# Graph network: neighbour means, eight-head attention and output attention over sorted edges

A Trainium2 kernel in raw Bass, and a series of changes to it. Each change is traced through the code, then its result is given.

The edges are counting-sorted twice, by source and by destination: the vector engine makes one mask per node tile, matmuls count and rank the masked edges, and `set_positions` collects the ranks from PSUM. Batches of one-hot matmuls then place index, row and weight fields into sorted chunks of 128 edges, in a ring of two buffers guarded by `col_free`, `col_ready` and `fields_ready`. Layer 0 walks 116 quads of four chunks: the pool queue gathers rows, the scalar engine scales them, matmuls sum them into PSUM groups, and the vector engine adds each group to its node tile. Dense layers and two attention passes follow, with tables written to DRAM and gathered again. All ordering between the engines is by explicit semaphores, several of which start with a credit for the free ring slots.

## The inputs

The reference program's inputs, by name, type and shape:

~~~text
x: float32 [3125, 256]
src: int32 [53125]
dst: int32 [53125]
edge_weight: float32 [53125]
L1_gnn_W_heads: float32 [8, 64, 256]
L1_gnn_b_heads: float32 [8, 64]
L1_gnn_a_heads: float32 [8, 128]
L1_gnn_g_heads: float32 [8, 64]
L1_gnn_beta_heads: float32 [8, 64]
L1_gnn_W_out: float32 [256, 512]
L1_gnn_b_out: float32 [256]
L1_gnn_a_out: float32 [512]
L1_gnn_g_out: float32 [256]
L1_gnn_beta_out: float32 [256]
~~~

## The kernel

This version passes the check below. Parts that the changes do not touch are left out, as marked.

~~~python
import concourse.bass as bass
from concourse import mybir
from contextlib import ExitStack
F32 = mybir.dt.float32
I32 = mybir.dt.int32
BF16 = mybir.dt.bfloat16
FP16 = mybir.dt.float16
U16 = mybir.dt.uint16
ALU = mybir.AluOpType
ACT = mybir.ActivationFunctionType
AX = mybir.AxisListType
P = 128
N = 3125
C = 256
HALF = C // 2
E = 53125
HEADS, D = 8, 64
HD = HEADS * D
T = -(-N // P)
LAST = N - (T - 1) * P
COLS = 420
FULL = E // COLS
TAIL = E - FULL * COLS
GP = 2
GROUPS = (E + T * (GP * P - 1)) // (GP * P)
CHUNKS = GROUPS * GP
QUAD = 4
QUADS = CHUNKS // QUAD
UNROLL = 4
SLOTS = UNROLL * QUAD
TILE_AT = 4
ROUNDS = CHUNKS // SLOTS
W1 = HD + HEADS
W2 = C + 1
BATCH = 10
BATCHES = COLS // BATCH
CODE = 1 << 13
ACT_COLS = (3, 4, 4, 4)
CUT = (0, 14 * SLOTS, CHUNKS)
WIDEST = max(CUT[1], CHUNKS - CUT[1])
SPREAD = 52
RING = 2
FIELDS = 5 * P
SLOT_W = BATCH * (FIELDS + WIDEST) // 2
BLOCK = 5
HEAD_BLOCKS = [range(t, min(T, t + 4)) for t in range(0, T, 4)]
EPS = 1e-5
ALPHA = 0.2
GROUP = GP * P
def tiles_done(groups):
    return sum(1 for t in range(T) if (E + (t + 1) * (GROUP - 1)) // GROUP <= groups)
FIRST = next(q for q in range(QUADS) if tiles_done(2 * q + 2))
BLOCKS = [range(tiles_done(2 * q), tiles_done(2 * q + 2)) for q in range(FIRST, QUADS)]
SUMS0 = 6
HEAD_EARLY = 2
HEAD_AT = [next(q for q in range(QUADS) if tiles_done(2 * q + 2) >= HEAD_BLOCKS[n].stop) + 1 for n in range(HEAD_EARLY)]
assert HEAD_AT[-1] + 6 < QUADS
EARLY = BLOCKS[-3].stop
assert tiles_done(GROUPS) == T and all(1 <= len(b) <= 2 for b in BLOCKS) and len(BLOCKS) < 16
assert CHUNKS % SLOTS == 0 and CHUNKS <= 512 and P * COLS >= E and FULL < P and COLS % BATCH == 0
assert SLOT_W <= 12 * HD and T % BLOCK == 0 and all(c % 2 == 0 for c in CUT)
def build(nc, x, src, dst, edge_weight, W_heads, b_heads, a_heads, g_heads, beta_heads,
          W_out, b_out, a_out, g_out, beta_out, out):
    ctx = ExitStack()
    with ctx:
        def sb(name, shape, dt=F32):
            return ctx.enter_context(nc.sbuf_tensor(name, shape, dt))
        def sem(name):
            return ctx.enter_context(nc.semaphore(name))
        ctx.enter_context(nc.allow_non_contiguous_dma(reason="small weight vectors"))
        bank = [ctx.enter_context(nc.psum_tensor(f"bank{i}", [P, 512], F32)) for i in range(8)]
        turned = [bank[i][:, 0:QUAD * P // 2].bitcast(BF16) for i in range(2)]
        table_a = nc.dram_tensor("table_a", (T * P, HALF), F32, kind="Internal").ap()
        table_b = nc.dram_tensor("table_b", (T * P, HALF), F32, kind="Internal").ap()
        table_1 = nc.dram_tensor("table_1", (T * P, W1), F32, kind="Internal").ap()
        table_2 = nc.dram_tensor("table_2", (T * P, W2), F32, kind="Internal").ap()
# ... lines 77 to 91 left out
        def carve(at, a, b):
            return scratch[:, at:at + a * b].rearrange("p (a b) -> p a b", a=a)
# ... lines 94 to 104 left out
        def row_of(n, width=COLS):
            return scratch2[:, n * COLS:n * COLS + width]
# ... lines 107 to 133 left out
        def pairs(row, dt):
            return given[:, row, :].bitcast(dt).rearrange("p (c two) -> p c two", two=2)
# ... lines 136 to 154 left out
        def ring_field(slot, f, dt=BF16):
            a = (scratch if slot == 0 else sort_ring)[:, f * BATCH * P // 2:(f + 1) * BATCH * P // 2]
            return a.bitcast(dt).rearrange("p (j c) -> p j c", c=P)
        oh_lane = [ring_field(r, 0) for r in range(RING)]
        oh_w = [[ring_field(r, 1), ring_field(r, 2, FP16)] for r in range(RING)]
        oh_row = [ring_field(r, 3, FP16) for r in range(RING)]
        oh_node = [ring_field(r, 4, FP16) for r in range(RING)]
        s_lo = {o: sb(f"s_lo_{o}", [P, CHUNKS]) for o in "SD"}
        s_idx = {o: sb(f"s_idx_{o}", [P, CHUNKS], I32) for o in "SD"}
        s_w = {o: sb(f"s_w_{o}", [P, CHUNKS]) for o in "SD"}
        rdeg = sb("rdeg", [P, T, 1])
        rows_near = sb("rows_near", [P, SLOTS // 2, W1])
        rows_far = given[:, :, :].rearrange("p a c -> p (a c)")[:, 0:SLOTS // 2 * W1].rearrange("p (a c) -> p a c", c=W1)
        rows0 = rows_near[:, :, :].rearrange("p a c -> p (a c)")[:, 0:SLOTS * (HALF + 1)].rearrange("p (a c) -> p a c", c=HALF + 1)
        chunk_rows = rows_near[:, :, :].rearrange("p a c -> p (a c)")[:, SLOTS * (HALF + 1):SLOTS * (HALF + 1) + BATCH * WIDEST // 2]
        oh_chunk = [a.bitcast(BF16).rearrange("p (j c) -> p j c", c=WIDEST) for a in (scratch[:, BATCH * FIELDS // 2:SLOT_W], chunk_rows)]
        def sum0(g):
            return bank[4 + g // 2 % 3][:, g % 2 * (HALF + 1):(g % 2 + 1) * (HALF + 1)]
        def scores1(t):
            return bank[7 if t % 2 else 1][:, 0:2 * HEADS]
        def row_slots(a, n):
            return (rows_near if a < SLOTS // 2 else rows_far)[:, a % (SLOTS // 2):a % (SLOTS // 2) + n, :]
        oh = sb("oh", [P, SLOTS, P])
        oh_flat = oh[:, :, :].rearrange("p a c -> p (a c)")
        wh = oh_flat[:, 0:4 * C].rearrange("p (k c) -> p k c", c=C)
        wo = oh_flat[:, 4 * C:4 * C + 2 * HD].rearrange("p (k c) -> p k c", c=HD)
        z_rings = [rows_near[:, :, :].rearrange("p a c -> p (a c)")[:, 0:4 * HD], rows_near[:, :, :].rearrange("p a c -> p (a c)")[:, 4 * HD:8 * HD],
                   oh_flat[:, 0:4 * HD]]
        def square_of(t):
            if t < HEAD_BLOCKS[HEAD_EARLY].start:
                return square_early[t % 4 // 2][:, t % 2 * HD:(t % 2 + 1) * HD]
            return square[:, t % 8, :]
        def square_frees(t):
            return t - 3 if t < HEAD_BLOCKS[HEAD_EARLY].start else t - 7
        def two_tiles(n, step):
            a = HEAD_BLOCKS[n].start + 2 * step
            return range(a, a + 2)
        def z_block(n, k):
            return z_rings[n % 3][:, k * HD:(k + 1) * HD]
        def exp_block(n, k):
            at = (n % 2 * 4 + k) * HD
            return given[:, :, :].rearrange("p a c -> p (a c)")[:, at:at + HD]
# ... lines 197 to 278 left out
        exp_made = sem("exp_made")
        z_made = sem("z_made")
        centred = sem("centred")
        squared = sem("squared")
        square_used = sem("square_used")
        gained = sem("gained")
        offset_in_psum = sem("offset_in_psum")
        offset_added = sem("offset_added")
        exp_ready = sem("exp_ready")
        z_done = sem("z_done")
        final_ready = sem("final_ready")
        q_out = [sem(f"q_out{i}") for i in range(4)]
        rank_banks = (bank[6:8] + bank[4:6], bank[4:7])
        def batch_after(step):
            return (step + 1) * BATCHES // SPREAD - 1 if step < SPREAD and (step + 1) * BATCHES // SPREAD > step * BATCHES // SPREAD else None
        def part_beside(phase, step):
            if phase == 0 and step >= CUT[1] // QUAD:
                return 2, "D", 0, batch_after(step - CUT[1] // QUAD)
            return (1, "S", 1, batch_after(step)) if phase == 0 else (3, "D", 1, batch_after(step))
        def tile_numbers(engine, o, at, n):
            return nc.values_load_multi_w_load_instructions(
                group_tile[o][0:1, bass.ds(at, n)], engines=[engine], min_val=0, max_val=T - 1,
                skip_runtime_bounds_check_because="clamped to T - 1 when made")[1]
        block = ctx.enter_context(nc.Block())
        @block.sync
        def _(sp):
            sp.wait_ge(q_pad, 3)
            for k, d, a in (("src", src, nat["src"]), ("dst", dst, nat["dst"]), ("w", edge_weight, nat_w)):
                sp.dma_start(a[0:FULL, :], d[0:FULL * COLS].rearrange("(p c) -> p c", c=COLS)).then_inc(q_edges[k], 16)
                sp.dma_start(a[FULL:FULL + 1, 0:TAIL], d[FULL * COLS:E][None, :]).then_inc(q_edges[k], 16)
            sp.dma_start(wh[:, :, :], W_heads.rearrange("(k q) d f -> (q d) k f", q=2)).then_inc(q_weights, 16)
            sp.wait_ge(q_pad, 4)
# ... lines 311 to 322 left out
            for table, half in ((table_a, 0), (table_b, 1)):
                sp.dma_start(table.rearrange("(t p) c -> p t c", p=P),
                             work[:, :, half * HALF:(half + 1) * HALF]).then_inc(tab_ab, 16)
            sp.wait_ge(edges_sorted, 4)
            sp.dma_start(bias["1"], b_heads.rearrange("h d -> (h d)").partition_broadcast(P)).then_inc(q_gains, 16)
# ... lines 328 to 332 left out
            for o, table, width, landed in (("1", table_1, W1, tab_1), ("2", table_2, W2, tab_2)):
                for t in range(T):
                    sp.wait_ge(dense_dve[o], t + 1)
                    sp.dma_start(table[t * P:(t + 1) * P, :], (stage_1 if o == "1" else stage_2)[:, t % 4, 0:width]).then_inc(landed[t % 4], 16)
            for t in range(T):
                n = P if t < T - 1 else LAST
# ... lines 339 to 343 left out
        def _(pool):
# ... lines 345 to 347 left out
            def gather(table, to, order, c):
                nc.gpsimd.indirect_dma_start(
                    out=to, out_offset=None, in_=table[:, :],
                    in_offset=bass.IndirectOffsetOnAxis(ap=s_idx[order][:, c:c + 1], axis=0),
                ).then_inc(gathered[c % SLOTS], 16)
            def gather_layer0(phase, order, table):
                for c in range(CHUNKS):
                    if c in CUT:
                        pool.wait_ge(edges_sorted, phase * 2 + CUT.index(c) + 1)
                    pool.wait_ge(chunks_summed, phase * CHUNKS + c + 1)
                    gather(table, rows0[:, c % SLOTS, 0:HALF], order, c)
            def gather_layer1(o, table, width):
# ... lines 360 to 366 left out
            def link(ins):
                linked[0] += 1
                ins.then_inc(pool_chain, 1)
                pool.wait_ge(pool_chain, linked[0])
            g = nc.gpsimd
            def both(a):
                return a.unsqueeze(2).to_broadcast([P, COLS, 2])
# ... lines 374 to 396 left out
            def clear(o, t, width):
                n = next(n for n, b in enumerate(BLOCKS if o == "1" else HEAD_BLOCKS) if t in b)
                pool.wait_ge(featT_psum[o], n + 1 if o == "1" else 4 * (n + 1))
                nc.gpsimd.memset(work[:, t, 0:width], 0.0).then_inc(acc_cleared, 1)
            for t in range(T):
# ... lines 402 to 428 left out
        def _(act):
            def place_fields(part, o, b):
                n = part * BATCHES + b
                act.wait_ge(lane_ready, n + 1)
                for j in range(BATCH):
# ... lines 434 to 436 left out
                    if j < ACT_COLS[part]:
                        last = nc.scalar.activation(oh_node[n % RING][:, j, :], oh_lane[n % RING][:, j, :], ACT.Copy,
                                                    scale=node_f[o][:, c:c + 1])
                last.then_inc(fields_ready, 1)
            def scale_rows(o, phase, q):
                for k in range(QUAD):
                    c, slot = q * QUAD + k, (q * QUAD + k) % SLOTS
                    act.wait_ge(gathered[slot], 16 * (phase * ROUNDS + c // SLOTS + 1))
                    nc.scalar.activation(rows0[:, slot, 0:HALF], rows0[:, slot, 0:HALF], ACT.Copy,
                                         scale=s_w[o][:, c:c + 1]).then_inc(rows_scaled, 1)
            def normalise(t):
                nc.scalar.activation(norm[:, bass.ds(t, 1), :].rearrange("p t c -> p (t c)"), xs[:, bass.ds(t, 1), :].rearrange("p t c -> p (t c)"),
                                     ACT.Relu, bias=nbias[:, bass.ds(t, 1)], scale=rstd[:, bass.ds(t, 1)]).then_inc(normed, 1)
# ... lines 450 to 505 left out
            def attend(o):
                heads = HEADS if o == "1" else 1
                def one_hots(q, u):
# ... lines 509 to 511 left out
                    for k in range(QUAD):
                        last = nc.scalar.activation(off_by[:, side + k, :], iota_f[:, 0:P], ACT.Abs, scale=-1.0,
                                                    bias=s_lo["S"][:, bass.ds(q * QUAD + k, 1)])
                    last.then_inc(off_made[o], 1)
                    act.wait_ge(off_made[o], q + 1)
                    nc.scalar.activation(oh[:, u % UNROLL * QUAD:(u % UNROLL + 1) * QUAD, :], off_by[:, side:side + QUAD, :], ACT.Relu,
                                         scale=-1.0, bias=ones[:, 0:1]).then_inc(oh_ready[o], 1)
                def transposed(q, u):
                    act.wait_ge(ohT_psum[o], q + 1)
                    nc.scalar.activation(ohT[:, u % 2, :], turned[u % 2], ACT.Copy).then_inc(ohT_ready[o], 1)
                def weights(q, u):
                    act.wait_ge(lrelu_ready[o], q + 1)
                    nc.scalar.activation(e_att[:, u % 2, 0:QUAD * heads], lrelu[:, u % 2, 0:QUAD * heads], ACT.Exp,
                                         scale=-1.0).then_inc(e_ready[o], 1)
# ... lines 526 to 572 left out
            def head_deviations(n):
                a, b = HEAD_BLOCKS[n].start, HEAD_BLOCKS[n].stop
                act.wait_ge(head_vars, n + 1)
                nc.scalar.activation(head_var[:, a:b, :], head_var[:, a:b, :], ACT.Sqrt, bias=eps[:, :], scale=1.0 / D).then_inc(head_std, 1)
# ... lines 577 to 595 left out
        def _(pe):
            def count_columns(n, t, mask):
                pe.wait_ge(masked, n * T + t + 1)
                nc.tensor.matmul(bank[6][0:T, 0:COLS], pick[:, t, :], mask, start=(t == 0), stop=(t == T - 1)).then_inc(counted, 1)
            def tile_totals(n):
                pe.wait_ge(columns_added, n + 1)
                nc.tensor.matmul(bank[6][:, COLS:COLS + T], summed[:, COLS - 1:COLS].to_broadcast([T, P]), ident[0:T, 0:T],
                                 start=True, stop=True).then_inc(offsets, 1)
            def rank_tile(n, t, mask):
                if t == 0:
                    pe.wait_ge(base_made, n + 1)
                if n == 1:
                    pe.wait_ge(masked, 2 * T + t + 1)
                if t >= len(rank_banks[n]):
                    pe.wait_ge(placed_in, n * T + t + 1 - len(rank_banks[n]))
                to = rank_banks[n][t % len(rank_banks[n])][:, 0:COLS]
                nc.tensor.matmul(to, before[:, :], mask, start=True, stop=False)
                nc.tensor.matmul(to, unsplit[:, t:t + 1].to_broadcast([P, P]), base_split[:, :], start=False, stop=True).then_inc(ranked, 1)
            def tile_row(n):
                pe.wait_ge(tiles_found, n + 1)
                pe.wait_ge(placed_in, (n + 1) * T)
                for j in range(2):
                    last = nc.tensor.matmul(bank[5][0:1, j * P:(j + 1) * P], tile_of[:, j:j + 1], ident[:, :],
                                            start=True, stop=True)
                last.then_inc(tiles_in_row, 1)
            pe.wait_ge(consts_made, 1)
            for t in range(T):
                count_columns(0, t, in_tile[:, t, :])
            tile_totals(0)
            pe.wait_ge(q_weights, 16 * 9)
            for k in range(4):
                for m in range(2):
                    nc.tensor.transpose(bank[m][:, k * P:(k + 1) * P], wh[:, k, m * P:(m + 1) * P], ident[:, :])
            for k in range(2):
                for m in range(4):
# ... lines 631 to 643 left out
            for k in range(2):
                last = nc.tensor.matmul(bank[5][:, 16:18], bo_col[:, k:k + 1].to_broadcast([P, P]), ao[:, k:k + 3:2],
                                        start=(k == 0), stop=(k == 1))
            last.then_inc(pe_chain, 1)
            def place(part, h, b):
                n, at, to = part * BATCHES + b, CUT[h], CUT[h + 1]
                if b == 0 and part >= 2:
                    pe.wait_ge(edges_sorted, part - 1)
                pe.wait_ge(col_ready, n + 1)
                pe.wait_ge(fields_ready, n + 1)
                for j in range(BATCH):
                    start, stop = b == 0 and j == 0, b == BATCHES - 1 and j == BATCH - 1
                    chunks = oh_chunk[n % RING][:, j, 0:to - at]
                    for f, w_bank in enumerate((bank[0], bank[7])):
                        nc.tensor.matmul(w_bank[:, at:to], oh_w[n % RING][f][:, j, :], chunks, start=start, stop=stop)
                    nc.tensor.matmul(bank[1][:, at:to], oh_node[n % RING][:, j, :], chunks, start=start, stop=stop)
                    last = nc.tensor.matmul(bank[2][:, at:to], oh_row[n % RING][:, j, :], chunks, start=start, stop=stop)
                last.then_inc(col_free, 1)
            def sum_rows(o, phase, q):
                pe.wait_ge(oh_ready[o], q + 1)
                for k in range(QUAD):
                    c = q * QUAD + k
                    g, slot = c // GP, c % SLOTS
                    if k == 0:
                        pe.wait_ge(sum_free[o], g + QUAD // GP)
                    pe.wait_ge(rows_scaled, phase * CHUNKS + c + 1)
                    nc.tensor.matmul(sum0(g), oh[:, slot, :], rows0[:, slot, :],
                                     start=(k % GP == 0), stop=(k % GP == GP - 1)).then_inc(chunks_summed, 1)
            for t in range(T):
                if t == 2:
                    pe.wait_ge(w_evac, 1)
                rank_tile(0, t, in_tile[:, t, :])
            tile_row(0)
            for b in range(BATCHES):
                for t in range(2 * b, min(T, 2 * b + 2)):
                    count_columns(1, t, mask_now[:, t % 4, :])
                if b == 14:
                    tile_totals(1)
                for t in range(2 * (b - 16), min(T, 2 * (b - 15))) if b >= 16 else ():
                    rank_tile(1, t, mask_now[:, t % 4, :])
                if b == 31:
                    tile_row(1)
                place(0, 0, b)
            def block_dense(n):
                pe.wait_ge(featT_ready["1"], n + 1)
                for t in BLOCKS[n]:
                    at = (t - BLOCKS[n].start) * C
                    if t >= 2:
                        pe.wait_ge(dense_dve["1"], t - 1)
                    for k in range(2):
                        nc.tensor.matmul(bank[2 + t % 2][:, 0:HD], featT[:, n % 2, at + k * P:at + (k + 1) * P], whT[:, k, :],
                                         start=(k == 0), stop=(k == 1))
                    for k in range(2):
                        last = nc.tensor.matmul(scores1(t), featT[:, n % 2, at + k * P:at + (k + 1) * P], ahT[:, k, :],
                                                start=(k == 0), stop=(k == 1))
                    last.then_inc(dense_psum["1"], 1)
            def block_transposes(n):
                pe.wait_ge(normed, T + BLOCKS[n].stop)
                if n >= 1:
                    pe.wait_ge(featT_ready["1"], n)
                for t in BLOCKS[n]:
                    at = (t - BLOCKS[n].start) * C
                    for k in range(2):
                        last = nc.tensor.transpose(bank[0][:, at + k * P:at + (k + 1) * P], norm[:, t, k * P:(k + 1) * P], ident[:, :])
                last.then_inc(featT_psum["1"], 1)
            def beside_rows(q):
                n = q - FIRST - 4
                if 0 <= n - 1 < len(BLOCKS):
                    block_dense(n - 1)
                if 0 <= n < len(BLOCKS):
                    block_transposes(n)
            for o, phase in (("S", 0), ("D", 1)):
                for q in range(QUADS):
                    sum_rows(o, phase, q)
                    part, po, h, b = part_beside(phase, q)
                    if b is not None:
                        place(part, h, b)
                    if phase:
                        beside_rows(q)
            for q in range(QUADS, QUADS + 5):
                beside_rows(q)
            def head_transposes(n):
                pe.wait_ge(head_normed, HEAD_BLOCKS[n].stop)
                for k in range(4):
                    if n >= 1:
                        pe.wait_ge(featT_ready["2"], 4 * (n - 1) + k + 1)
                    for t in HEAD_BLOCKS[n]:
                        j = t - HEAD_BLOCKS[n].start
                        last = nc.tensor.transpose(bank[k][:, j * P:(j + 1) * P], work[:, t, k * P:(k + 1) * P], ident[:, :])
                    last.then_inc(featT_psum["2"], 1)
            def head_dense(n):
                pe.wait_ge(z_made, 4 * n + 4)
                for t in HEAD_BLOCKS[n]:
# ... lines 737 to 739 left out
                    for k in range(4):
                        last = nc.tensor.matmul(bank[4 + t % 4][:, 0:C + 2], z_block(n, k)[:, j * P:(j + 1) * P], woT[:, k, :],
                                                start=(k == 0), stop=(k == 3))
                    last.then_inc(dense_psum["2"], 1)
            def dense_2():
                for n in range(len(HEAD_BLOCKS) + 2):
# ... lines 746 to 749 left out
            def attend(o):
                heads, width = (HEADS, HD) if o == "1" else (1, C)
                def transposed(q, u):
                    pe.wait_ge(oh_ready[o], q + 1)
                    for k in range(QUAD):
                        upper = oh[:, u % UNROLL * QUAD + k, :].bitcast(BF16)[:, 1:2 * P:2]
                        last = nc.tensor.transpose(turned[u % 2][:, k * P:(k + 1) * P], upper, ident_bf[:, :])
                    last.then_inc(ohT_psum[o], 1)
                def source_scores(q, u, tiles):
                    pe.wait_ge(ohT_ready[o], q + 1)
                    if q == 0:
                        pe.wait_ge(s_split, int(o))
                    for k in range(QUAD):
                        for f in range(3):
                            last = nc.tensor.matmul(bank[2 + u % 2][:, k * heads:(k + 1) * heads], ohT[:, u % 2, k * P:(k + 1) * P],
                                                    s_parts[:, f, bass.ds(tiles[k // 2], 1), 0:heads].rearrange("p t h -> p (t h)"),
                                                    start=(f == 0), stop=(f == 2))
                    last.then_inc(ssrc_ready[o], 1)
                def sums(q, u):
                    for k in range(QUAD):
# ... lines 770 to 804 left out
        def _(dve):
            v = nc.vector
            linked = [0]
            def link(ins):
                linked[0] += 1
                ins.then_inc(dve_chain, 1)
                dve.wait_ge(dve_chain, linked[0])
            v.memset(nat["src"][:, :], T * P).then_inc(q_pad, 1)
            v.memset(nat["dst"][:, :], T * P).then_inc(q_pad, 1)
            v.memset(nat_w[:, :], 0.0).then_inc(q_pad, 1)
            v.memset(ah[:, :], 0.0).then_inc(q_pad, 1)
# ... lines 816 to 843 left out
            def tile_statistics(t):
                v.bn_stats(stats[:, bass.ds(t, 1), :].rearrange("p t c -> p (t c)"),
                           xs[:, bass.ds(t, 1), :].rearrange("p t c -> p (t c)")).then_inc(stats_ready, 1)
            def tile_moments(t, before):
                dve.wait_ge(stats_ready, t + (before + 1))
                v.bn_aggr(mv[:, t, :], stats[:, t, :]).then_inc(moments_ready, 1)
            def scales(n, a, b):
                dve.wait_ge(std_ready, n + 1)
                link(v.reciprocal(rstd[:, a:b], rstd[:, a:b]))
                v.scalar_tensor_tensor(out=nbias[:, a:b], in0=mv[:, a:b, 0], scalar=-1.0, in1=rstd[:, a:b],
                                       op0=ALU.mult, op1=ALU.mult).then_inc(nb_ready, 1)
            def at_t(a, t):
                return a[:, bass.ds(t, 1), :].rearrange("p t c -> p (t c)")
            def split_key(key):
                link(v.tensor_scalar(lo_i[:, :], key, 7, None, ALU.logical_shift_right))
                link(v.tensor_copy(tile_no, lo_i[:, :]))
            def weight_bits():
                w = nat_w.bitcast(I32)
                v.tensor_scalar(w_low, w, (1 << 12) - 1, None, ALU.bitwise_and)
                v.tensor_scalar(w_mid, w, 12, 15, ALU.logical_shift_right, ALU.bitwise_and)
            def index_bits(key):
                v.tensor_scalar(row_bits, key, P - 1, 4, ALU.bitwise_and, ALU.logical_shift_left).then_inc(bits_made, 1)
            def mask_tile(t, mask):
                v.tensor_scalar(mask, tile_no, float(t), None, ALU.is_equal).then_inc(masked, 1)
            def add_columns(n):
                dve.wait_ge(counted, T * (n + 1))
                v.tensor_tensor_scan(summed, ones[0:T, :], bank[6][0:T, 0:COLS], 0.0, ALU.mult, ALU.add).then_inc(columns_added, 1)
            def first_positions(n):
                dve.wait_ge(offsets, n + 1)
                link(v.tensor_scalar(cap[:, :], bank[6][:, COLS:COLS + T], float(GP * P - 1), None, ALU.add))
                link(v.tensor_copy(cap_i[:, :], cap[:, :]))
                link(v.tensor_scalar(cap_i[:, :], cap_i[:, :], 8, None, ALU.logical_shift_right))
                link(v.tensor_copy(cap[:, :], cap_i[:, :]))
                link(v.tensor_tensor_scan(cap_sum[:, :], ones[:, 0:T], cap[:, :], 0.0, ALU.mult, ALU.add))
                link(v.tensor_sub(first[:, :], cap_sum[:, :], cap[:, :]))
                link(v.scalar_tensor_tensor(out=on_tile[:, :], in0=first[0:T, :], scalar=float(GP * P), in1=ident[0:T, 0:T],
                                            op0=ALU.mult, op1=ALU.mult))
                link(v.tensor_reduce(first_col[:, :], on_tile[:, :], AX.X, ALU.add))
                dve.wait_ge(columns_added, n + 1)
                link(v.scalar_tensor_tensor(out=base, in0=summed, scalar=first_col[:, :], in1=bank[6][0:T, 0:COLS],
                                            op0=ALU.add, op1=ALU.subtract))
                link(v.tensor_copy(base_i, base))
                v.tensor_scalar(base_part, base_i, 8, None, ALU.logical_shift_right)
                link(v.tensor_scalar(base.bitcast(I32), base_i, 255, None, ALU.bitwise_and))
                v.tensor_copy(base_split[0:T, :], base_part)
                link(v.tensor_copy(base_split[32:32 + T, :], base.bitcast(I32)))
                dve.sem_inc(base_made, 1)
                link(v.tensor_scalar(pos[:, :], iota_f[:, 0:COLS], pad_at[:, :], None, ALU.add))
            def set_positions(n, t, mask):
                dve.wait_ge(ranked, n * T + t + 1)
                if t > 0:
                    dve.wait_ge(placed_in, n * T + t)
                v.copy_predicated(pos[:, :], mask.bitcast(U16), rank_banks[n][t % len(rank_banks[n])][:, 0:COLS]).then_inc(placed_in, 1)
            def group_tiles(n):
                for j in range(2):
                    link(v.tensor_scalar(on_row[:, :], cap_sum[:, :], group_no[:, j:j + 1], 0.0, ALU.is_le, ALU.add,
                                         accum_out=tile_of[:, j:j + 1]))
                v.tensor_scalar(tile_of[:, :], tile_of[:, :], float(T - 1), None, ALU.min).then_inc(tiles_found, 1)
            def chunks_and_lanes(o, n):
                dve.wait_ge(placed_in, (n + 1) * T)
                link(v.tensor_copy(pos_i[:, :], pos[:, :]))
                link(v.tensor_scalar(lo_i[:, :], pos_i[:, :], P - 1, None, ALU.bitwise_and))
                link(v.tensor_copy(lane[o], lo_i[:, :].unsqueeze(2).to_broadcast([P, COLS, 2])))
                link(v.tensor_scalar(lo_i[:, :], pos_i[:, :], 7, None, ALU.logical_shift_right))
                link(v.tensor_copy(chunk[o], lo_i[:, :].unsqueeze(2).to_broadcast([P, COLS, 2])))
                dve.wait_ge(tiles_in_row, n + 1)
                v.tensor_copy(group_tile[o][0:1, TILE_AT:], bank[5][0:1, 0:GROUPS])
            def place_batch(part, o, h, b):
                n, width = part * BATCHES + b, CUT[h + 1] - CUT[h]
                slot = n % RING
                def two(a):
                    return a.rearrange("p j (c two) -> p j c two", two=2)
                def along(a, w, skip=0):
                    return a[:, b * BATCH + skip:(b + 1) * BATCH, :].unsqueeze(2).to_broadcast([P, BATCH - skip, w // 2, 2])
                def across(a, w):
                    return a.rearrange("p (c two) -> p c two", two=2).unsqueeze(1).to_broadcast([P, BATCH, w // 2, 2])
                dve.wait_ge(col_free, n + 1)
                v.tensor_tensor(two(oh_lane[slot]), across(iota_lane[:, :], P), along(lane[o], P), ALU.is_equal).then_inc(lane_ready, 1)
                v.tensor_tensor(two(oh_chunk[slot][:, :, 0:width]), across(iota_chunk[:, CUT[h]:CUT[h + 1]], width),
                                along(chunk[o], width), ALU.is_equal)
                dve.wait_ge(lane_ready, n + 1)
                for f in range(2):
                    v.tensor_tensor(two(oh_w[slot][f]), two(oh_lane[slot]), along(w_coded[f], P), ALU.mult)
                skip = ACT_COLS[part]
                v.tensor_tensor(two(oh_node[slot][:, skip:, :]), two(oh_lane[slot][:, skip:, :]), along(node_coded[o], P, skip),
                                ALU.mult).then_inc(col_ready, 1)
            def merge(part, o, h):
                at, to = CUT[h], CUT[h + 1]
                high, low, node, row = [a[:, at:to].bitcast(I32) for a in (bank[0], bank[7], bank[1], bank[2])]
                s_bits, s_mid = s_odd[:, 0:to - at].bitcast(I32), s_node[:, 0:to - at].bitcast(I32)
                dve.wait_ge(col_free, RING + (part + 1) * BATCHES)
                v.tensor_scalar(s_idx[o][:, at:to], node, 13, (1 << 12) - 1, ALU.logical_shift_right, ALU.bitwise_and)
                link(v.tensor_scalar(s_mid, row, 17, 255, ALU.logical_shift_right, ALU.bitwise_and))
                v.tensor_scalar(s_bits, row, 1, 15 << 12, ALU.logical_shift_right, ALU.bitwise_and)
                link(v.tensor_scalar(s_lo[o][:, at:to], s_mid, -1.0, None, ALU.add))
                link(v.tensor_scalar(s_mid, low, 13, (1 << 12) - 1, ALU.logical_shift_right, ALU.bitwise_and))
                link(v.tensor_tensor(s_bits, s_bits, s_mid, ALU.bitwise_or))
                link(v.tensor_tensor(s_w[o][:, at:to].bitcast(I32), s_bits, high, ALU.bitwise_or))
                dve.sem_inc(edges_sorted, 1)
            def one_hots(o, phase, q):
                dve.wait_ge(chunks_summed, phase * CHUNKS + q * QUAD + QUAD)
                v.tensor_tensor(oh[:, q * QUAD % SLOTS:q * QUAD % SLOTS + QUAD, :],
                                (iota_f[:, 0:P] if phase and q >= FIRST else iota_sum).unsqueeze(1).to_broadcast([P, QUAD, P]),
                                s_lo[o][:, q * QUAD:(q + 1) * QUAD].unsqueeze(2).to_broadcast([P, QUAD, P]),
                                ALU.is_equal).then_inc(oh_ready[o], 1)
            def add_group(o, acc, tile, g, psum, banks):
                dve.wait_ge(sum_free[o], g + banks)
                a = acc[:, bass.ds(tile, 1), :].rearrange("p t c -> p (t c)")
                v.tensor_add(a, a, psum).then_inc(sum_free[o], 1)
            def add_sums(o, phase, q, tiles):
                dve.wait_ge(chunks_summed, SLOTS + phase * CHUNKS + QUAD * (q + 1))
                for j in range(2):
                    g = q * 2 + j
                    add_group(o, acc[o], tiles[j], g, sum0(g), SUMS0)
            def layer0(o, phase, between):
                one_hots(o, phase, 0)
                for q in range(QUADS + 2):
                    if q % 4 == 0:
                        tiles = tile_numbers(mybir.EngineType.DVE, o, TILE_AT + 2 * q - 4, min(8, GROUPS + 4 - 2 * q))
                    if q + 1 < QUADS:
                        one_hots(o, phase, q + 1)
                    if q >= 2:
                        add_sums(o, phase, q - 2, tiles[q % 4 * 2:q % 4 * 2 + 2])
                    part, po, h, b = part_beside(phase, q)
                    if b is not None:
                        place_batch(part, po, h, b)
                        if b == BATCHES - 1:
                            merge(part, po, h)
                    between(q)
            def degrees(o, a, b):
                link(v.tensor_tensor(rdeg[:, a:b, :], acc[o][:, a:b, HALF:HALF + 1], ones[:, a:b].unsqueeze(2), ALU.max))
                link(v.reciprocal(rdeg[:, a:b, :], rdeg[:, a:b, :]))
            def add_means(o, half, a, b):
                mean = acc[o][:, a:b, 0:HALF]
                link(v.tensor_tensor(mean, mean, rdeg[:, a:b, :].to_broadcast([P, b - a, HALF]), ALU.mult))
                link(v.tensor_tensor(half[:, a:b, :], half[:, a:b, :], mean, ALU.add))
# ... lines 980 to 983 left out
            add_columns(0)
            dve.wait_ge(q_edges["dst"], 32)
            dve.wait_ge(q_edges["w"], 32)
            weight_bits()
# ... lines 988 to 990 left out
            for t in range(T):
                set_positions(0, t, in_tile[:, t, :])
            chunks_and_lanes("S", 0)
            split_key(nat["dst"])
            dve.wait_ge(q_x, 32)
            dve.wait_ge(fields_made, 1)
            dve.wait_ge(w_evac, 1)
            v.tensor_copy(iota_sum, iota_f[:, 0:P])
            link(v.tensor_copy(pairs_kept, pairs_made[:, :]))
            for b in range(BATCHES):
                for t in range(2 * b, min(T, 2 * b + 2)):
                    tile_statistics(t)
                    if t >= 4:
                        dve.wait_ge(counted, T + t - 3)
                    mask_tile(t, mask_now[:, t % 4, :])
                for t in range(max(0, 2 * b - 2), min(T, 2 * b)):
                    tile_moments(t, 0)
                if b == 14:
                    add_columns(1)
                    index_bits(nat["dst"])
                if b == 15:
                    scales(0, 0, T)
                if b == 16:
                    first_positions(1)
                    group_tiles(1)
                for t in range(2 * (b - 17), min(T, 2 * (b - 16))) if b >= 17 else ():
                    set_positions(1, t, mask_now[:, t % 4, :])
                for t in range(2 * (b - 16), min(T, 2 * (b - 15))) if b >= 16 else ():
                    if t >= 4:
                        dve.wait_ge(placed_in, T + t - 3)
                    mask_tile(t, mask_now[:, t % 4, :])
                place_batch(0, "S", 0, b)
            chunks_and_lanes("D", 1)
            merge(0, "S", 0)
            dve.wait_ge(acc_zeroed, T // BLOCK)
            dve.wait_ge(pe_chain, 1)
            dve.wait_ge(fields_made, 2)
            layer0("S", 0, lambda q: None)
            dve.wait_ge(acc_zeroed, T // BLOCK + 1)
            def dense(o, width, ns, s_src, landed, t):
                dve.wait_ge(dense_psum[o], t + 1)
                if t >= 4:
                    dve.wait_ge(landed[t % 4], 16 * (t // 4))
                psum = bank[2 + t % 2] if o == "1" else bank[4 + t % 4]
                to = (stage_1 if o == "1" else stage_2)[:, t % 4, :]
                v.tensor_tensor(to[:, 0:width], psum[:, 0:width], bias[o], ALU.add)
                s = scores1(t) if o == "1" else psum[:, width:width + 2]
                b_s = bah if o == "1" else bao
                v.tensor_tensor(s_src[:, t, :], s[:, 0:ns], b_s[:, 0:ns], ALU.add)
                v.tensor_tensor(to[:, width:width + ns], s[:, ns:2 * ns], b_s[:, ns:2 * ns], ALU.add).then_inc(dense_dve[o], 1)
# ... lines 1041 to 1054 left out
            def beside_rows(q):
                if q == 56:
                    dve.wait_ge(sum_free["S"], GROUPS + SUMS0)
                    degrees("S", 0, T)
                if q >= 60 and q % 4 == 0 and (q - 60) // 4 < T // BLOCK:
# ... lines 1060 to 1087 left out
            def per_head(a):
                return a.rearrange("p (h d) -> p h d", h=HEADS)
            def head_sums(tiles):
                for t in tiles:
                    last = v.tensor_reduce(head_mean[:, t, :], per_head(work[:, t, :]), AX.X, ALU.add)
                link(last)
            def head_means(n):
                a, b = HEAD_BLOCKS[n].start, HEAD_BLOCKS[n].stop
                v.tensor_scalar(head_mean[:, a:b, :], head_mean[:, a:b, :], 1.0 / D, None, ALU.mult).then_inc(head_sum, 1)
            def head_centre(n, tiles):
                dve.wait_ge(head_sum, n + 1)
# ... lines 1099 to 1101 left out
            def head_squares(tiles):
                for t in tiles:
                    dve.wait_ge(squared, t + 1)
                    v.tensor_reduce(head_var[:, t, :], per_head(square_of(t)), AX.X, ALU.add).then_inc(square_used, 1)
            def head_variances(n):
                head_squares(HEAD_BLOCKS[n])
                dve.wait_ge(square_used, HEAD_BLOCKS[n].stop)
                dve.sem_inc(head_vars, 1)
# ... lines 1110 to 1121 left out
            def attend(o):
# ... lines 1123 to 1132 left out
                def scores(i, q, u):
# ... lines 1134 to 1142 left out
                    v.scalar_tensor_tensor(out=lrelu[:, u % 2, 0:n], in0=score[:, u % 2, 0:n], scalar=ALPHA,
                                           in1=score[:, u % 2, 0:n], op0=ALU.mult, op1=ALU.max).then_inc(lrelu_ready[o], 1)
                def messages(q, u):
                    dve.wait_ge(e_ready[o], q + 1)
# ... lines 1147 to 1178 left out
                add_groups(QUADS - 1, UNROLL - 1, tile_numbers(mybir.EngineType.DVE, "S", TILE_AT + GROUPS - 2, 2))
            v.tensor_scalar(cols_neg, cols, -1.0, None, ALU.mult).then_inc(cols_made, 1)
            dve.wait_ge(acc_cleared, T)
            dve.wait_ge(dense_dve["1"], T)
            attend("1")
            dve.wait_ge(sum_free["1"], GROUPS + 4)
            def head_scale(n):
                a, b = HEAD_BLOCKS[n].start, HEAD_BLOCKS[n].stop
                dve.wait_ge(head_std, n + 1)
                v.reciprocal(head_var[:, a:b, :], head_var[:, a:b, :]).then_inc(head_scales, 1)
            def head_elu(n):
                w = P * len(HEAD_BLOCKS[n])
                for k in range(4):
                    dve.wait_ge(exp_made, 4 * n + k + 1)
                    z = z_block(n, k)[:, 0:w]
                    v.scalar_tensor_tensor(out=z, in0=exp_block(n, k)[:, 0:w], scalar=-1.0, in1=z, op0=ALU.add, op1=ALU.max).then_inc(z_made, 1)
            dve.wait_ge(square_used, HEAD_BLOCKS[HEAD_EARLY].start)
            dve.sem_inc(head_vars, HEAD_EARLY)
# ... lines 1197 to 1211 left out
            attend("2")
            dve.wait_ge(sum_free["2"], GROUPS + 4)
            def finish(t):
                dve.wait_ge(exp_ready, t + 1)
                y = work[:, t, 0:C]
                v.scalar_tensor_tensor(out=y, in0=neg_exp[t % 4], scalar=-1.0, in1=y, op0=ALU.add, op1=ALU.max).then_inc(z_done, 1)
            for q in range(QUADS, QUADS + 3):
                beside_sums(q)
# ... lines 1220 to 1231 left out
_INS = ["x", "src", "dst", "edge_weight", "L1_gnn_W_heads", "L1_gnn_b_heads", "L1_gnn_a_heads", "L1_gnn_g_heads",
        "L1_gnn_beta_heads", "L1_gnn_W_out", "L1_gnn_b_out", "L1_gnn_a_out", "L1_gnn_g_out", "L1_gnn_beta_out"]
def kernel(**inputs):
# ... lines 1235 to 1240 left out
    for name in _INS:
        a = _np.ascontiguousarray(inputs[name])
        arrays[f"in_{name}"] = a
        args.append(nc.dram_tensor(f"in_{name}", a.shape, _mybir.dt.from_np(a.dtype), kind="ExternalInput").ap())
    args.append(nc.dram_tensor("out_x", (N, C), _mybir.dt.float32, kind="ExternalOutput").ap())
# ... lines 1246 to 1248 left out
~~~

## The check

Each version is built for the chip and then run in the instruction-level simulator with its race detector on. The run must end, and the outputs must be finite and agree with the reference within bounds. A version can fail by a data race (a PSUM bank conflict among them), a semaphore race, a deadlock, NaN or inf, wrong values, a read of memory that it has not written, or a refusal by the build. The simulator fills memory that was never written with NaN and refuses most reads of bytes that still belong to an earlier tile.

## Change 1, to the kernel above

~~~diff
--- before.py
+++ after.py
@@ -52,6 +52,9 @@
 FIRST = next(q for q in range(QUADS) if tiles_done(2 * q + 2))
 BLOCKS = [range(tiles_done(2 * q), tiles_done(2 * q + 2)) for q in range(FIRST, QUADS)]
 SUMS0 = 6
+COUNTED_AT = (T + 1) // 2 + 1
+RANK_AT = COUNTED_AT + 3
+assert RANK_AT + T < CUT[1] // QUAD - 4
 HEAD_EARLY = 2
 HEAD_AT = [next(q for q in range(QUADS) if tiles_done(2 * q + 2) >= HEAD_BLOCKS[n].stop) + 1 for n in range(HEAD_EARLY)]
 assert HEAD_AT[-1] + 6 < QUADS
@@ -169,7 +172,7 @@
         chunk_rows = rows_near[:, :, :].rearrange("p a c -> p (a c)")[:, SLOTS * (HALF + 1):SLOTS * (HALF + 1) + BATCH * WIDEST // 2]
         oh_chunk = [a.bitcast(BF16).rearrange("p (j c) -> p j c", c=WIDEST) for a in (scratch[:, BATCH * FIELDS // 2:SLOT_W], chunk_rows)]
         def sum0(g):
-            return bank[4 + g // 2 % 3][:, g % 2 * (HALF + 1):(g % 2 + 1) * (HALF + 1)]
+            return bank[4 + g // 3 % 2][:, g % 3 * (HALF + 1):(g % 3 + 1) * (HALF + 1)]
         def scores1(t):
             return bank[7 if t % 2 else 1][:, 0:2 * HEADS]
         def row_slots(a, n):
@@ -288,7 +291,8 @@
         z_done = sem("z_done")
         final_ready = sem("final_ready")
         q_out = [sem(f"q_out{i}") for i in range(4)]
-        rank_banks = (bank[6:8] + bank[4:6], bank[4:7])
+        rank_banks = (bank[6:8] + bank[4:6], bank[6:7])
+        row_bank = (bank[5], bank[6])
         def batch_after(step):
             return (step + 1) * BATCHES // SPREAD - 1 if step < SPREAD and (step + 1) * BATCHES // SPREAD > step * BATCHES // SPREAD else None
         def part_beside(phase, step):
@@ -615,7 +619,7 @@
                 pe.wait_ge(tiles_found, n + 1)
                 pe.wait_ge(placed_in, (n + 1) * T)
                 for j in range(2):
-                    last = nc.tensor.matmul(bank[5][0:1, j * P:(j + 1) * P], tile_of[:, j:j + 1], ident[:, :],
+                    last = nc.tensor.matmul(row_bank[n][0:1, j * P:(j + 1) * P], tile_of[:, j:j + 1], ident[:, :],
                                             start=True, stop=True)
                 last.then_inc(tiles_in_row, 1)
             pe.wait_ge(consts_made, 1)
@@ -675,15 +679,16 @@
                 rank_tile(0, t, in_tile[:, t, :])
             tile_row(0)
             for b in range(BATCHES):
-                for t in range(2 * b, min(T, 2 * b + 2)):
+                place(0, 0, b)
+            def ranks_beside(q):
+                for t in range(2 * (q - 1), min(T, 2 * q)) if q >= 1 else ():
                     count_columns(1, t, mask_now[:, t % 4, :])
-                if b == 14:
+                if q == COUNTED_AT + 1:
                     tile_totals(1)
-                for t in range(2 * (b - 16), min(T, 2 * (b - 15))) if b >= 16 else ():
-                    rank_tile(1, t, mask_now[:, t % 4, :])
-                if b == 31:
+                if 0 <= q - RANK_AT < T:
+                    rank_tile(1, q - RANK_AT, mask_now[:, (q - RANK_AT) % 4, :])
+                if q == RANK_AT + T:
                     tile_row(1)
-                place(0, 0, b)
             def block_dense(n):
                 pe.wait_ge(featT_ready["1"], n + 1)
                 for t in BLOCKS[n]:
@@ -714,6 +719,8 @@
                     block_transposes(n)
             for o, phase in (("S", 0), ("D", 1)):
                 for q in range(QUADS):
+                    if phase == 0:
+                        ranks_beside(q)
                     sum_rows(o, phase, q)
                     part, po, h, b = part_beside(phase, q)
                     if b is not None:
@@ -907,7 +914,7 @@
                 link(v.tensor_scalar(lo_i[:, :], pos_i[:, :], 7, None, ALU.logical_shift_right))
                 link(v.tensor_copy(chunk[o], lo_i[:, :].unsqueeze(2).to_broadcast([P, COLS, 2])))
                 dve.wait_ge(tiles_in_row, n + 1)
-                v.tensor_copy(group_tile[o][0:1, TILE_AT:], bank[5][0:1, 0:GROUPS])
+                v.tensor_copy(group_tile[o][0:1, TILE_AT:], row_bank[n][0:1, 0:GROUPS])
             def place_batch(part, o, h, b):
                 n, width = part * BATCHES + b, CUT[h + 1] - CUT[h]
                 slot = n % RING
@@ -1000,32 +1007,37 @@
             for b in range(BATCHES):
                 for t in range(2 * b, min(T, 2 * b + 2)):
                     tile_statistics(t)
+                for t in range(max(0, 2 * b - 2), min(T, 2 * b)):
+                    tile_moments(t, 0)
+                if b == 14:
+                    index_bits(nat["dst"])
+                if b == 15:
+                    scales(0, 0, T)
+                place_batch(0, "S", 0, b)
+            merge(0, "S", 0)
+            def ranks_beside(q):
+                for t in range(2 * q, min(T, 2 * q + 2)):
                     if t >= 4:
                         dve.wait_ge(counted, T + t - 3)
                     mask_tile(t, mask_now[:, t % 4, :])
-                for t in range(max(0, 2 * b - 2), min(T, 2 * b)):
-                    tile_moments(t, 0)
-                if b == 14:
+                if q == COUNTED_AT:
                     add_columns(1)
-                    index_bits(nat["dst"])
-                if b == 15:
-                    scales(0, 0, T)
-                if b == 16:
+                if q == COUNTED_AT + 1:
                     first_positions(1)
                     group_tiles(1)
-                for t in range(2 * (b - 17), min(T, 2 * (b - 16))) if b >= 17 else ():
+                t = q - RANK_AT
+                if 0 <= t < T:
                     set_positions(1, t, mask_now[:, t % 4, :])
-                for t in range(2 * (b - 16), min(T, 2 * (b - 15))) if b >= 16 else ():
-                    if t >= 4:
-                        dve.wait_ge(placed_in, T + t - 3)
-                    mask_tile(t, mask_now[:, t % 4, :])
-                place_batch(0, "S", 0, b)
-            chunks_and_lanes("D", 1)
-            merge(0, "S", 0)
+                if 0 <= t + 1 < T:
+                    if t + 1 >= 4:
+                        dve.wait_ge(placed_in, T + t - 2)
+                    mask_tile(t + 1, mask_now[:, (t + 1) % 4, :])
+                if t == T:
+                    chunks_and_lanes("D", 1)
             dve.wait_ge(acc_zeroed, T // BLOCK)
             dve.wait_ge(pe_chain, 1)
             dve.wait_ge(fields_made, 2)
-            layer0("S", 0, lambda q: None)
+            layer0("S", 0, ranks_beside)
             dve.wait_ge(acc_zeroed, T // BLOCK + 1)
             def dense(o, width, ns, s_src, landed, t):
                 dve.wait_ge(dense_psum[o], t + 1)
~~~

The change moves the counting and ranking of the destination sort from the first placement loop into layer 0's source quads, packs sum0 three groups to a bank in two banks, and gives the second ranking bank 6. Two things are to be checked: whether the waits on masked, counted, ranked and placed_in let both ranks_beside functions advance, and whether add_sums reads each group before matmuls reuse its columns.

In `ranks_beside` the vector engine makes masks 2q and 2q + 1 in quad q; the tensor engine counts them before `sum_rows` of quad q + 1, and mask t asks only for count t - 4. With T = 25 the counts end in quad 13, `add_columns(1)` runs in quad 14, and `tile_totals(1)` and `first_positions(1)` in quad 15. `rank_tile(1, t)`, in quad 17 + t, needs `masked` at 51 + t and `placed_in` at 25 + t, both supplied one quad earlier. Both sides advance.

`sum0` now gives bank 4 to groups 0, 1 and 2. Group 6 reuses group 0's columns and waits for `sum_free` at 8, two adds above the six credits that `add_group` needs for group 0. The columns are protected.

Group 2 belongs to quad 1; its first matmul waits for `oh_ready` at 2, `rows_scaled` at 5 and `sum_free` at 4, which is inside the credits, and none of these needs an add. `add_sums` for quad 0 waits for `chunks_summed` at 20, which covers chunks 0 to 3 alone. Chunk 4's matmul may therefore write bank 4 while the vector engine reads group 0 there, a data race.

Verdict: it fails with a data race.

Result: the version failed with a data race.

~~~text
PsumBankConflict: PSUM bank conflict (core 0): DVE READ(bank4) and the earlier PE WRITE(bank4) both use PSUM bank 4, partitions 0-31, and nothing orders them: the earlier instruction is PE instruction #1803 and engine DVE is only synchronized with PE instructions through #1800. Two engines may not access one 2048-byte PSUM bank within the same 32-partition quadrant at the same time, reads included and whether or not their bytes overlap (here partitions 0-127 on PE and 0-127 on DVE): the bank is one single-ported RAM per partition and the hardware does not arbitrate. On trn2 the NEFF runs to completion and NRT reports TRAINIUM_NC_ERROR_TYPE_PSUM_COLLISION (NRT_EXEC_COMPLETED_WITH_ERR, code 1004), a colliding read can return corrupted data and a colliding Activation or DVE write is mostly dropped; measured for every pairing of a PE write, an Activation read or write and a DVE read or write in one block, clean across quadrants and across banks. Order the two with a semaphore wait, or put them on different banks. (neuron-cc's scheduler fences such pairs, in a pass concourse does not run; Tile serializes the accesses to each PSUM bank.)
[cut]
~~~

## Change 2, to the kernel above

~~~diff
--- before.py
+++ after.py
@@ -288,7 +288,8 @@
         z_done = sem("z_done")
         final_ready = sem("final_ready")
         q_out = [sem(f"q_out{i}") for i in range(4)]
-        rank_banks = (bank[6:8] + bank[4:6], bank[4:7])
+        rank_banks = (bank[6:8] + bank[4:6], bank[6:7])
+        row_bank = (bank[5], bank[6])
         def batch_after(step):
             return (step + 1) * BATCHES // SPREAD - 1 if step < SPREAD and (step + 1) * BATCHES // SPREAD > step * BATCHES // SPREAD else None
         def part_beside(phase, step):
~~~

The change cuts the second entry of rank_banks from banks 4 to 6 to bank 6 alone and defines a tuple row_bank. Two things are to be checked: whether the placed_in wait in rank_tile and the ranked wait in set_positions can always be met in both engines' program order, and whether add_columns and first_positions finish reading bank 6 before rank_tile(1, 0, ...) writes it.

`rank_banks[1]` now has length 1, so `rank_tile(1, t)` with t >= 1 waits for `placed_in` at 25 + t, the increment of `set_positions(1, t - 1)`. In iteration b the tensor engine issues ranks 2(b - 16) and 2(b - 16) + 1. The second needs the first one's placement, which the vector engine makes in iteration b + 1. To get there it passes `place_batch(0, "S", 0, b)`, whose `col_free` wait of b + 1 includes RING = 2 credits and so needs only placements 0 to b - 2, already issued by the tensor engine. `set_positions` then waits for `ranked`, raised by the first rank. No circle forms.

`add_columns(1)` and `first_positions(1)` read bank 6. The scan is covered by `dve.wait_ge(columns_added, n + 1)`, and the two other reads go through `link`, which waits for completion. Only then does `dve.sem_inc(base_made, 1)` run, and `rank_tile(1, 0, ...)` waits for `base_made` at 2.

`tile_row(1)` waits for `placed_in` at 50, so every bank 6 rank is read before layer 0's sums.

Verdict: it passes the check.

Result: the version passed the check.

## Change 3, to the kernel above

~~~diff
--- before.py
+++ after.py
@@ -169,7 +169,7 @@
         chunk_rows = rows_near[:, :, :].rearrange("p a c -> p (a c)")[:, SLOTS * (HALF + 1):SLOTS * (HALF + 1) + BATCH * WIDEST // 2]
         oh_chunk = [a.bitcast(BF16).rearrange("p (j c) -> p j c", c=WIDEST) for a in (scratch[:, BATCH * FIELDS // 2:SLOT_W], chunk_rows)]
         def sum0(g):
-            return bank[4 + g // 2 % 3][:, g % 2 * (HALF + 1):(g % 2 + 1) * (HALF + 1)]
+            return bank[4 + g // 3 % 2][:, g % 3 * (HALF + 1):(g % 3 + 1) * (HALF + 1)]
         def scores1(t):
             return bank[7 if t % 2 else 1][:, 0:2 * HEADS]
         def row_slots(a, n):
~~~

The change makes sum0 place groups three to a bank in banks 4 and 5 instead of two to a bank in banks 4, 5 and 6. Two things are to be checked: whether the sum_free wait in sum_rows keeps matmuls off columns that add_group has yet to read, and whether matmuls into one group are safe beside vector reads of another in the same bank.

`sum_rows` writes groups 2q and 2q + 1 in quad q, after `pe.wait_ge(sum_free[o], g + QUAD // GP)` with g = 2q, a wait for 2q + 2. `add_group` waits for 6 before group 0, so six credits precede the first add, and quad q starts once groups through 2q - 5 are added. Two banks of three still make six places, so quad q reuses the columns of groups 2q - 6 and 2q - 5, both already read. The columns are protected.

Bank 4 now holds groups 0, 1 and 2, from quads 0 and 1. Chunk 4, the first matmul of group 2, waits for `oh_ready` at 2, `sum_free` at 4 and `rows_scaled` at 5; none of these needs an add. `add_sums` for quad 0 waits for `chunks_summed` at 20, that is 16 credits and chunks 0 to 3.

Nothing orders chunk 4's write against the read of group 0. The Trainium skill's page "PSUM — Partial Sum Buffer" states that two engines on one bank and quadrant collide even at disjoint columns, so this is a data race.

Verdict: it fails with a data race.

Result: the version failed with a data race.

~~~text
PsumBankConflict: PSUM bank conflict (core 0): DVE READ(bank4) and the earlier PE WRITE(bank4) both use PSUM bank 4, partitions 0-31, and nothing orders them: the earlier instruction is PE instruction #1879 and engine DVE is only synchronized with PE instructions through #1878. Two engines may not access one 2048-byte PSUM bank within the same 32-partition quadrant at the same time, reads included and whether or not their bytes overlap (here partitions 0-127 on PE and 0-127 on DVE): the bank is one single-ported RAM per partition and the hardware does not arbitrate. On trn2 the NEFF runs to completion and NRT reports TRAINIUM_NC_ERROR_TYPE_PSUM_COLLISION (NRT_EXEC_COMPLETED_WITH_ERR, code 1004), a colliding read can return corrupted data and a colliding Activation or DVE write is mostly dropped; measured for every pairing of a PE write, an Activation read or write and a DVE read or write in one block, clean across quadrants and across banks. Order the two with a semaphore wait, or put them on different banks. (neuron-cc's scheduler fences such pairs, in a pass concourse does not run; Tile serializes the accesses to each PSUM bank.)
[cut]
~~~
